# A change to a kernel

A Trainium2 kernel in raw Bass. Each change is traced through the code before it is run; then its result is given, and at the end why.

## The inputs

From the reference program:

~~~python
kernel_name = 'mk_gnn_preln_d2_gnn_r8_5d7da8'
~~~

The reference program's inputs, by name, type and shape:

~~~text
x: float32 [6250, 512]
src: int32 [100000]
dst: int32 [100000]
edge_attr_4: float32 [100000, 4]
edge_attr_8: float32 [100000, 8]
L0_gnn_W0: float32 [512, 512]
L0_gnn_b0: float32 [512]
L0_gnn_lw0: float32 [512, 512]
L0_gnn_lb0: float32 [512]
L0_gnn_g0: float32 [512]
L0_gnn_be0: float32 [512]
L0_gnn_W1: float32 [512, 512]
L0_gnn_b1: float32 [512]
L0_gnn_lw1: float32 [512, 512]
L0_gnn_lb1: float32 [512]
L0_gnn_g1: float32 [512]
L0_gnn_be1: float32 [512]
L0_gnn_pw: float32 [512, 512]
L0_gnn_pb: float32 [512]
L1_gnn_W_up0: float32 [128, 128]
L1_gnn_W_up1: float32 [128, 128]
L1_gnn_W_mlp1: float32 [8, 64]
L1_gnn_W_mlp2: float32 [64, 64]
L1_gnn_W_mlp3: float32 [64, 64]
L1_gnn_W_mlp4: float32 [64, 512]
L1_gnn_W_out0: float32 [256, 128]
L1_gnn_W_out1: float32 [256, 128]
~~~

## The kernel

This version passes the check below. Parts that the changes do not touch are left out, as marked.

~~~python
from contextlib import ExitStack
import concourse.bass as bass
from concourse import mybir
P = 128
N, D, E = 6250, 512, 100000
NW = (N + P - 1) // P
NPAD = NW * P
TAIL = N - (NW - 1) * P
NT = 784
NG = NT // 2
NB = 8
NK = 6
PADW = 8
# ... lines 14 to 20 stand in the diff
RB = 8
EPS = 1e-5
SILU_2MOM = 1.679177
AVG = 10.0
ALU = mybir.AluOpType
ACT = mybir.ActivationFunctionType
F32 = mybir.dt.float32
BF16 = mybir.dt.bfloat16
F16 = mybir.dt.float16
I32 = mybir.dt.int32
X = mybir.AxisListType.X
def build(nc, a, out):
    with ExitStack() as ctx:
        def sb(name, shape, dt=F32):
            return ctx.enter_context(nc.sbuf_tensor(name, shape, dt))
        def sem(name):
            return ctx.enter_context(nc.semaphore(name))
        def dram(name, shape, dt=F32):
            return nc.dram_tensor(name, shape, dt).ap()
        hid_d = dram("hid_d", (NG, P, P))
        tab_d = [dram("tab0_d", (NPAD, 2 * D), F16), dram("tab1_d", (NPAD, 2 * D), F16)]
        r0_d = dram("r0_d", (NPAD, D))
        hl_d = [dram("hl0_d", (NPAD, D)), dram("hl1_d", (NPAD, D))]
        x1_d = dram("x1_d", (NPAD, D))
        up_d = dram("up_d", (NPAD, D))
        ext_d = dram("ext_d", (2, NG))
        rng_d = dram("rng_d", (NW, 2), I32)
        ps = ctx.enter_context(nc.psum_tensor("bank", [P, 8, D], F32))
        bank = [ps[:, i, :] for i in range(8)]
        src_i = sb("src_i", [P, NT + BT], I32)
        dst_f = sb("dst_f", [P, NT])
        y_t = sb("y_t", [P, NT * 4])
        ident = sb("ident", [P, P])
        iota = sb("iota", [P, P])
        iota_w = sb("iota_w", [P, P])
        iota_s = sb("iota_s", [P, P])
        zeros = sb("zeros", [P, D], BF16)
        eps = sb("eps", [P, 1])
        rdeg = sb("rdeg", [P, NW])
        dinv = sb("dinv", [P, NW])
        rng = sb("rng", [P, 2 * NW], I32)
        rngb = sb("rngb", [P, 2, NW + PADW], I32)
        apart = sb("apart", [P, NW])
        dup = sb("dup", [P, 2, NW])
        dse = sb("dse", [P, 2, NW])
        dsq = sb("dsq", [P, NW])
        bound = sb("bound", [P, 2, 8])
        dense_w = sb("dense_w", [P, 5, KC, D])
        W = {k: dense_w[:, i, :, :] for i, k in enumerate(("W0", "lw0", "W1", "lw1", "pw"))}
        wup = sb("wup", [P, 2, P])
        w1 = sb("w1", [2 * RB, P])
        w2 = sb("w2", [P, P])
        w3 = sb("w3", [P, P])
        w4 = sb("w4", [P, D])
        wo = sb("wo", [P, 4, P])
        bia = {k: sb("v_" + k, [P, D]) for k in ("b1", "lb1", "g1", "be1", "pb")}
# ... lines 77 to 86 left out
        dst_g = ring[0:NG // 4, 5 * NT:5 * NT + 1024].bitcast(I32)
# ... lines 88 to 90 left out
        ext = sb("ext", [NG // 4, 2, 4])
# ... lines 92 to 130 left out
        extb = tout[0:NW, :, :].rearrange("p b n -> p (b n)").bitcast(F32)[:, 0:2 * NG].rearrange("p (a g) -> p a g", a=2)
        asc, asc_i, rtmp, rtmp2 = (t[0:NW, 0:NG] for t in (xw, x1, uo, xs))
# ... lines 133 to 169 left out
        first = (0, NG // 8, NG // 4)
        def peeled(eng, stages):
            depth = max(d for d, _ in stages)
            for w in range(depth + 1):
                for d, f in stages:
                    if w - d >= 0:
                        f(w - d)
            with eng.Fori(depth + 1, NW) as w:
                for d, f in stages:
                    f(w - d)
            for w in range(NW, NW + depth):
                for d, f in stages:
                    if w - d < NW:
                        f(w - d)
        def tiles(eng, stages):
            depth = max(d for d, _ in stages)
            first = depth + depth % 2 + 2
# ... lines 187 to 190 left out
            for tile in range(first):
                at(tile)
            with eng.Fori(first // 2, NW // 2) as j:
# ... lines 194 to 198 left out
        def before(eng, sm, tile, back=2):
            if not isinstance(tile, int) or tile >= back:
                eng.wait_ge(sm, tile - (back - 1))
        def after(eng, sm, w, per=1):
            if isinstance(w, int):
# ... lines 204 to 207 left out
        def looped(eng, body, n):
            body(0)
            with eng.Fori(1, n) as i:
                body(i)
        def rows(t, w):
            return t[w * P:(w + 1) * P, :] if isinstance(w, int) else t[bass.ds(w * P, P), :]
        def col(t, w):
            return t[:, w:w + 1] if isinstance(w, int) else t[:, bass.ds(w, 1)]
        def packed(eng, k, w, bits, top, least):
            at = rngb[0:1, k, w:w + 1] if isinstance(w, int) else rngb[0:1, k, bass.ds(w, 1)]
            both = eng.value_load(at, min_val=0, max_val=(top << bits) + top)
            lo = eng.snap(both & ((1 << bits) - 1)).with_bounds(min_val=0, max_val=top - least)
            return lo, eng.snap(both >> bits).with_bounds(min_val=least, max_val=top)
        def window_range(eng, w):
            return packed(eng, 1, w, 9, NG, MINV)
        def block_range(eng, w):
            return packed(eng, 0, w, 8, NT // BT, 1)
        def pick(eng, sel, lo, hi, body):
            if hi - lo == 1:
                body(lo)
                return
            mid = (lo + hi) // 2
            with eng.If(sel < mid):
                pick(eng, sel, lo, mid, body)
            with eng.Else():
                pick(eng, sel, mid, hi, body)
        def over_windows(eng, window):
            window(0)
            with eng.Fori(1, NW - 1) as w:
                window(w)
            window(NW - 1)
        def over_sets(eng, window):
            window(0, 0)
            with eng.Fori(0, NW // 2 - 1) as j:
# ... lines 242 to 260 left out
        def sums(w, h):
            if isinstance(w, int):
# ... lines 263 to 270 left out
        def _(sp):
# ... lines 272 to 292 left out
            sp.dma_start(extb[:, :, :], ext_d.rearrange("(o a) g -> o a g", o=1).broadcast_to([NW, 2, NG])).then_inc(s_extld, 16)
            def load_x(tile, q, b):
                before(sp, n_h, tile)
                if isinstance(tile, int) and tile == NW - 1:
                    sp.dma_start(xin[0:TAIL, b, :], a["x"][N - TAIL:N, :]).then_inc(x_in[b], 16)
                else:
                    sp.dma_start(xin[:, b, :], rows(a["x"], tile)).then_inc(x_in[b], 16)
            def store_table(tile, q, b):
                sp.wait_ge(n_out, tile + 1)
                sp.dma_start(rows(tab_d[0], tile), tout[:, b, :]).then_inc(t_st[b], 16)
                sp.wait_ge(n_hl, tile + 1)
                sp.dma_start(rows(hl_d[0], tile), hl_out[b][:, :]).then_inc(hl_st[b], 16)
            sp.wait_ge(s_rcol, 1)
            sp.dma_start(rng_d, rcol_i[:, :]).then_inc(s_rst, 16)
            sp.wait_ge(s_rst, 16)
            sp.dma_start(rng[:, :], rng_d.rearrange("(o w) k -> o (w k)", o=1).broadcast_to([P, 2 * NW])).then_inc(s_rld, 16)
            tiles(sp, [(0, load_x), (8, store_table)])
            for b in range(2):
                sp.wait_ge(t_st[b], 16 * (NW // 2 + 1 - b))
                sp.wait_ge(hl_st[b], 16 * (NW // 2 + 1 - b))
            for L in range(2):
                S = G[L]
                def load_hl(w, S=S, L=L):
                    after(sp, S["y_read"], w)
                    sp.dma_start(hlw[:, :], rows(hl_d[L], w)).then_inc(S["hl_in"], 16)
                def store_r(w, S=S):
                    sp.wait_ge(S["relu_done"], w + 1)
                    sp.dma_start(rows(r0_d, w), r[:, :]).then_inc(S["r_stored"], 16)
                def store_tab(w, S=S):
                    sp.wait_ge(S["tab_ready"], w + 1)
                    sp.dma_start(rows(tab_d[1], w), tout[:, 0, :]).then_inc(S["tab_stored"], 16)
                def store_hl(w, S=S):
                    sp.wait_ge(S["hl_ready"], w + 1)
                    sp.dma_start(rows(hl_d[1], w), agg[:, :]).then_inc(S["hl_stored"], 16)
                def load_r0(w, S=S):
                    after(sp, S["xs_ready"], w)
                    sp.dma_start(r0w[:, :], rows(r0_d, w)).then_inc(S["r0_in"], 16)
                def load_x(w, S=S):
                    after(sp, S["x1_ready"], w)
                    if isinstance(w, int) and w == NW - 1:
                        sp.dma_start(xw[0:TAIL, :], a["x"][N - TAIL:N, :]).then_inc(S["x_in"], 16)
                    else:
                        sp.dma_start(xw[:, :], rows(a["x"], w)).then_inc(S["x_in"], 16)
                def store_x1(w, S=S):
                    sp.wait_ge(S["x1_ready"], w + 1)
                    sp.dma_start(rows(x1_d, w), x1[:, :]).then_inc(S["x1_stored"], 16)
                def store_up(w, S=S):
                    sp.wait_ge(S["up_ready"], w + 1)
                    sp.dma_start(rows(up_d, w), uo[:, :]).then_inc(S["up_stored"], 16)
                if L == 0:
                    peeled(sp, [(0, load_hl), (1, store_r), (3, store_tab), (3, store_hl)])
                    sp.wait_ge(S["r_stored"], 16 * NW)
                    sp.wait_ge(S["tab_stored"], 16 * NW)
                    sp.wait_ge(S["hl_stored"], 16 * NW)
                else:
                    peeled(sp, [(0, load_hl), (0, load_r0), (2, load_x), (3, store_x1), (4, store_up)])
                    sp.wait_ge(S["x1_stored"], 16 * NW)
                    sp.wait_ge(S["up_stored"], 16 * NW)
            sp.wait_ge(hid_out, 16 * (NG // 4))
            c = sp.alloc_register("sp_tp_count")
# ... lines 353 to 358 stand in the diff
                        sp.wait_ge(M["w_done"], n)
                        sp.reg_add(c, c, 1)
                        sp.dma_start(hid[:, b, :], hid_d[bass.ds(g, 1), :, :].rearrange("g p e -> p (g e)")).then_inc(
                            M["hid_in"][b], 16)
                    pick(sp, sp.snap(n % 2), 0, 2, load)
            def load_x1(w):
                after(sp, M["out_ready"], w)
                sp.dma_start(xw[:, :], rows(x1_d, w)).then_inc(M["x1_in"], 16)
            def store_out(w):
                sp.wait_ge(M["out_ready"], w + 1)
                if isinstance(w, int) and w == NW - 1:
# ... lines 370 to 376 stand in the diff
            g_.iota(iota_i[:, :], [[1, P]], base=0, channel_multiplier=0).then_inc(s_cst, 1)
            g_.iota(pid_i[:, :], [[1, 1]], base=0, channel_multiplier=1).then_inc(s_cst, 1)
            g_.iota(asc_i[:, :], [[1, NG]], base=1, channel_multiplier=0).then_inc(s_cst, 1)
            g_.iota(wlo_i[:, :], [[1, 1]], base=0, channel_multiplier=P).then_inc(s_cst, 1)
            g_.memset(eps[:, :], EPS).then_inc(s_cst, 1)
            g_.memset(zeros[:, :], 0.0).then_inc(s_cst, 1)
            g_.memset(src_i[:, NT:], 0).then_inc(s_cst, 1)
            g_.memset(ones, 1.0).then_inc(s_cst, 1)
            g_.memset(w1[:, :], 0.0).then_inc(s_wz, 1)
            g_.memset(w2[:, :], 0.0).then_inc(s_wz, 1)
            g_.memset(w3[:, :], 0.0).then_inc(s_wz, 1)
            def affine(tile, q, b):
                g_.wait_ge(n_t, tile + 1)
                g_.tensor_tensor(tn[:, b, :], tn[:, b, :], bia["g0"][:, :], ALU.mult)
                g_.drain()
                before(g_, n_tr, tile)
                g_.tensor_tensor(t32[:, b, :], tn[:, b, :], bia["be0"][:, :], ALU.add).then_inc(n_g, 1)
            tiles(g_, [(0, affine)])
            def gathers(S, table, name, buffers, ring_v, idx_t):
                c = g_.alloc_register(f"pool_{name}_count")
                g_.reg_mov(c, 1)
                def body(w):
                    lo, hi = window_range(g_, w)
                    with g_.Fori(lo, hi) as g:
                        n = g_.snap(c)
                        landed = g_.snap((n + (buffers - 1 - LAG)) // buffers * 32)
                        g_.wait_ge(S["u_used"], n)
                        def gather(b):
                            g_.tensor_copy(idx_t[:, b, :], src_i[:, bass.ds(g * 2, 2)]).then_inc(S["idx_ready"], 1)
                            g_.wait_ge(S["idx_ready"], c)
                            g_.reg_add(c, c, 1)
                            for k in range(2):
                                g_.indirect_dma_start(ring_v[:, b, k, :], None, table,
                                                      bass.IndirectOffsetOnAxis(idx_t[:, b, k:k + 1], 0)).then_inc(S["got"][b], 16)
                            with g_.If(n > LAG):
                                g_.wait_ge(S["got"][(b - LAG) % buffers], landed)
                                g_.nop().then_inc(S["arrived"], 1)
                        pick(g_, g_.snap(n % buffers), 0, buffers, gather)
                peeled(g_, [(0, body)])
                total = g_.snap(c)
                for b in range(buffers):
                    g_.wait_ge(S["got"][b], g_.snap((total - 1 + (buffers - b) % buffers) // buffers * 32))
                g_.nop().then_inc(S["arrived"], LAG)
            def gathers_ahead(S, table, name):
                g, hi, w = (g_.alloc_register(f"pool_{name}_{k}") for k in ("block", "end", "next"))
                c = g_.alloc_register(f"pool_{name}_count")
                g_.reg_mov(c, 1)
                total = g_.value_load(rngb[0:1, 1, NW + PADW - 1:NW + PADW], min_val=NW, max_val=NW * (NT // BT))
                turns = g_.snap((total + (NK - 1)) // NK).with_bounds(min_val=2, max_val=NW * (NT // BT))
                lo_0, hi_0 = block_range(g_, 0)
                g_.reg_mov(g, lo_0)
                g_.reg_mov(hi, hi_0)
                g_.reg_mov(w, 1)
                g_.tensor_copy(idx_b[:, 1, :], src_i[:, bass.ds(g_.snap(lo_0 * BT), BT)]).then_inc(S["idx_ready"], 1)
                def advance():
                    at = g_.snap(w).with_bounds(min_val=1, max_val=NW + PADW - 2)
                    lo, end = packed(g_, 0, at, 8, NT // BT + 1, 1)
                    inside = g_.snap((g_.snap(g) + 1 - g_.snap(hi)) >> 31)
                    g_.reg_mov(g, lo + (g_.snap(g) + 1 - lo) * inside)
                    g_.reg_mov(hi, end + (g_.snap(hi) - end) * inside)
                    g_.reg_mov(w, g_.snap(w) + 1 - inside)
                    return g_.snap(g_.snap(g) * BT).with_bounds(min_val=0, max_val=NT)
                def gather(j, b):
# ... lines 440 to 450 left out
                    if not isinstance(j, int) or b > 0:
# ... lines 452 to 456 left out
                with g_.Fori(1, turns) as j:
# ... lines 458 to 475 left out
        def _(ac):
# ... lines 477 to 520 left out
            for L in range(2):
# ... lines 522 to 562 left out
                def act1(i):
                    ac.wait_ge(m1, i + 1)
                    if not isinstance(i, int) or i > 0:
                        ac.wait_ge(m2, i)
                    ac.activation(hA[:, 0, :], bank[4][:, :], ACT.Silu).then_inc(a1, 1)
                def act2(i):
                    ac.wait_ge(m2, i + 1)
                    if not isinstance(i, int) or i > 0:
                        ac.wait_ge(m3, i)
                    ac.activation(hB[:, 0, :], bank[5][:, :], ACT.Silu).then_inc(a2, 1)
                def act3(i):
                    ac.wait_ge(m3, i + 1)
                    to = hC[:, i % 2, :] if isinstance(i, int) else hC[:, bass.ds(i % 2, 1), :].rearrange("p b n -> p (b n)")
                    ac.activation(to, bank[6][:, :], ACT.Silu).then_inc(a3, 1)
                def load_ef(i):
                    if not isinstance(i, int) or i > 1:
                        ac.wait_ge(ef_in, i * 16)
                        ac.wait_ge(m1, i - 1)
                    to = ef[:, i % 2, :] if isinstance(i, int) else ef[:, bass.ds(i % 2, 1), :].rearrange("p b n -> p (b n)")
                    ac.dma_start(to, a["ef_t"][:, bass.ds(i * D, D)]).then_inc(ef_in, 16)
                def store_hid(i):
                    ac.wait_ge(a3, i + 1)
                    if not isinstance(i, int) or i > 0:
                        ac.wait_ge(hid_out, i * 16)
                    of = hC[:, i % 2, :] if isinstance(i, int) else hC[:, bass.ds(i % 2, 1), :].rearrange("p b n -> p (b n)")
# ... lines 588 to 590 left out
                ac.reg_mov(c, first[L] + 1)
                def radial(w, c=c, L=L):
                    lo, hi = block_range(ac, w)
                    with ac.Fori(lo, hi) as g:
                        n = ac.snap(c)
                        with ac.If(n < first[L + 1] - 3):
# ... lines 597 to 602 left out
                i = first[L]
# ... lines 604 to 614 left out
                if L == 0:
                    peeled(ac, [(1, relu_r), (3, high), (2, copy_at), (0, radial), (1, std), (1, scaled)])
                else:
                    peeled(ac, [(1, relu_r), (2, copy_xT), (4, copy_hT), (0, radial), (3, std), (3, relu_h), (4, up_out)])
                i = first[L + 1] - 1
                act3(i - 2)
                act2(i - 1)
                act1(i)
                store_hid(i - 2)
                act3(i - 1)
                act2(i)
                store_hid(i - 1)
                act3(i)
                store_hid(i)
            c = ac.alloc_register("act_tp_count")
            ac.reg_mov(c, 1)
            ac.wait_ge(hid_out, 16 * (NG // 4))
            ac.nop().then_inc(M["p2"], 1)
            lo_r, hi_r = ac.alloc_register("act_tp_lo"), ac.alloc_register("act_tp_hi")
            def weigh(g):
                n = ac.snap(c)
                u = ring_u[:, bass.ds(ac.snap(n % NU), 1), :, :].rearrange("p b k n -> p (b k) n")
                def pair(b):
                    ac.wait_ge(M["u_used"], n + (NU - 2))
                    ac.copy(yg[:, b, :], y_t[:, bass.ds(g * 8, 8)])
                    ac.drain()
                    ac.wait_ge(M["arrived"], n)
                    for k in range(2):
                        ins = ac.mul(q0[:, b, k, :], u[:, k, P:2 * P], yg[:, b, 4 * k + 1:4 * k + 2])
                    ins.then_inc(M["q0"], 1)
                    ac.wait_ge(M["t2"], n)
                    ac.wait_ge(M["seg_done"], n)
                    for k in range(2):
                        for m in range(3):
                            ac.mul(msg[:, b, k, 1, P + m * P:2 * P + m * P], t2[:, b, k, :],
                                   yg[:, b, 4 * k + 1 + m:4 * k + 2 + m])
                    for k in range(2):
                        ins = ac.mul(oh0[:, b, k, :], oh[:, b, k, :], yg[:, b, 4 * k:4 * k + 1])
                    ins.then_inc(M["p2"], 1)
                    ac.reg_add(c, c, 1)
                pick(ac, ac.snap(n % 2), 0, 2, pair)
            def next_range(w):
                lo, hi = window_range(ac, w)
                ac.reg_mov(lo_r, lo)
                ac.reg_mov(hi_r, hi)
            def keep_a(w, behind=0):
                ac.wait_ge(M["seg_done"], ac.snap(c) + (1 - behind))
                after(ac, M["turned"], w)
                ac.copy(mA[:, :], sums(w, 0)).then_inc(M["mA"], 1)
            def copy_mT(w):
                times = ac.snap(turned_r)
                after(ac, M["o_done"], w)
                ac.wait_ge(M["turned"], times)
                ac.reg_add(turned_r, turned_r, 1)
                ac.copy(mT[:, 0:4, :], sums(w, 0).rearrange("p (c n) -> p c n", c=4)).then_inc(M["mT_a"], 1)
            def window(w):
                lo, hi = ac.snap(lo_r), ac.snap(hi_r)
                if not isinstance(w, int) or w > 0:
# ... lines 673 to 682 stand in the diff
                    weigh(g)
            turned_r = ac.alloc_register("act_tp_turned")
            ac.reg_mov(turned_r, 1)
            next_range(0)
            over_windows(ac, window)
            keep_a(NW - 1)
            copy_mT(NW - 1)
        @block.vector
        def _(ve):
            ve.wait_ge(s_edge, 64)
            ve.tensor_scalar(hi_i[:, :], dst_i[:, :], 7, None, ALU.arith_shift_right)
            ve.tensor_scalar(lo_i[:, :], dst_i[:, :], 127, None, ALU.bitwise_and)
            ve.tensor_copy(dst_f[:, :], dst_i[:, :])
            for h in range(2):
                dg = dst_g[:, :].rearrange("p (q e) -> p q e", q=4)
                ve.tensor_reduce(ext[:, h, :], dg, X, ALU.min if h == 0 else ALU.max)
            ve.drain()
            ve.nop().then_inc(s_gext, 1)
            ve.tensor_copy(hi_f[:, :], hi_i[:, :])
            ve.tensor_copy(lo_f[:, :], lo_i[:, :])
            ve.wait_ge(s_cst, 8)
            ve.tensor_copy(iota[:, :], iota_i[:, :])
            ve.tensor_copy(pid[:, :], pid_i[:, :])
            ve.tensor_copy(asc[:, :], asc_i[:, :])
            ve.tensor_copy(wlo[:, :], wlo_i[:, :])
            ve.drain()
            ve.tensor_scalar(ident[:, :], iota[:, :], pid[:, 0:1], None, ALU.is_equal)
            ve.wait_ge(s_small, 16 * (len(bia) + 4 + 6 + 8))
            ve.tensor_tensor(bia["b0"][:, :], bia["b0"][:, :], bia["lb0"][:, :], ALU.add)
            ve.tensor_tensor(bia["b1"][:, :], bia["b1"][:, :], bia["lb1"][:, :], ALU.add)
            ve.tensor_copy(iota_t[:, :, :], iota[:, :].unsqueeze(2).broadcast_to([P, P, 8]))
            ve.drain()
            def degree_onehots(j):
                for b in range(2):
                    if not isinstance(j, int):
                        ve.wait_ge(oh_used, j * 2 - 1 + b)
                    at = bass.ds((j * 2 + b) * 8, 8)
                    ve.tensor_tensor(ohl[:, b, :, :], iota_t[:, :, :], lo_f[:, at].unsqueeze(1).broadcast_to([P, P, 8]),
                                     ALU.is_equal)
                    ve.tensor_tensor(ohh[:, b, :, :], iota_t[:, 0:NW, :], hi_f[:, at].unsqueeze(1).broadcast_to([P, NW, 8]),
                                     ALU.is_equal).then_inc(oh_rdy, 1)
            looped(ve, degree_onehots, NT // 16)
            ve.wait_ge(s_extld, 16)
            ve.tensor_scalar(rcol[:, 4:5], wlo[:, :], float(P), None, ALU.add)
            ve.tensor_scalar(rtmp[:, :], asc[:, :], -1.0, float(NG + 1), ALU.mult, ALU.add)
            ve.drain()
            ve.scalar_tensor_tensor(out=rtmp2[:, :], in0=extb[:, 1, :], scalar=wlo[:, 0:1], in1=rtmp[:, :],
                                    op0=ALU.is_ge, op1=ALU.mult)
            ve.drain()
            ve.tensor_reduce(rcol[:, 5:6], rtmp2[:, :], X, ALU.max)
            ve.drain()
            ve.tensor_scalar(rcol[:, 6:7], rcol[:, 5:6], -1.0, float(NG), ALU.mult, ALU.add)
            ve.scalar_tensor_tensor(out=rtmp2[:, :], in0=extb[:, 0, :], scalar=rcol[:, 4:5], in1=asc[:, :],
                                    op0=ALU.is_lt, op1=ALU.mult)
            ve.drain()
            ve.tensor_scalar(rcol[:, 0:1], rcol[:, 6:7], float(NG - MINV), None, ALU.min)
            ve.tensor_reduce(rcol[:, 5:6], rtmp2[:, :], X, ALU.max)
            ve.drain()
            ve.scalar_tensor_tensor(out=rcol[:, 1:2], in0=rcol[:, 0:1], scalar=float(MINV), in1=rcol[:, 5:6],
# ... lines 742 to 854 left out
            for L in range(2):
# ... lines 856 to 859 left out
                def onehots(w, S=S, c=c, end=end):
                    lo, hi = block_range(ve, w)
# ... lines 862 to 868 left out
                    if not isinstance(w, int) or w > 0:
# ... lines 870 to 874 left out
                    ve.reg_mov(end, hi - 1)
                    with ve.Fori(lo, hi) as g:
# ... lines 877 to 923 left out
                if L == 0:
                    peeled(ve, [(1, layer_out), (0, onehots), (3, low), (1, second_norm)])
                else:
                    peeled(ve, [(1, layer_out), (0, onehots), (1, project_in), (3, residual)])
# ... lines 928 to 933 left out
            lo_r, hi_r = ve.alloc_register("dve_tp_lo"), ve.alloc_register("dve_tp_hi")
            def messages(g):
                n = ve.snap(c)
                u = ring_u[:, bass.ds(ve.snap(n % NU), 1), :, :].rearrange("p b k n -> p (b k) n")
                def pair(b):
                    w = w_bank[b]
                    ve.wait_ge(M["seg_done"], n)
                    ve.tensor_tensor(oh[:, b, :, :], iota_w[:, :].unsqueeze(1).broadcast_to([P, 2, P]),
                                     dst_f[:, bass.ds(g * 2, 2)].unsqueeze(2).broadcast_to([P, 2, P]), ALU.is_equal)
                    ve.wait_ge(M["arrived"], n)
                    ve.wait_ge(M["w_done"], n + 2)
                    ve.tensor_tensor(t2[:, b, :, :], w[:, :, 2 * P:3 * P], u[:, :, 0:P], ALU.mult).then_inc(M["t2"], 1)
                    ve.tensor_tensor(msg[:, b, :, 0, 0:P], w[:, :, 0:P], u[:, :, 0:P], ALU.mult)
                    ve.wait_ge(M["q0"], n)
                    for k in range(2):
                        ve.scalar_tensor_tensor(out=q1[:, k, :], in0=u[:, k, 2 * P:3 * P],
                                                scalar=yg[:, b, 4 * k + 2:4 * k + 3],
                                                in1=q0[:, b, k, :], op0=ALU.mult, op1=ALU.add)
                    ve.drain()
                    for k in range(2):
                        ve.scalar_tensor_tensor(out=q2[:, k, :], in0=u[:, k, 3 * P:4 * P],
                                                scalar=yg[:, b, 4 * k + 3:4 * k + 4],
                                                in1=q1[:, k, :], op0=ALU.mult, op1=ALU.add)
                    for k in range(2):
                        ve.tensor_tensor(msg[:, b, k, 0, P:].rearrange("p (m u) -> p m u", m=3),
                                         w[:, k, P:2 * P].unsqueeze(1).broadcast_to([P, 3, P]),
                                         u[:, k, P:4 * P].rearrange("p (m u) -> p m u", m=3), ALU.mult)
                    ve.drain()
                    ve.tensor_tensor(msg[:, b, :, 1, 0:P], q2[:, :, :], w[:, :, 3 * P:4 * P], ALU.mult).then_inc(M["u_used"], 1)
                    ve.reg_add(c, c, 1)
                pick(ve, ve.snap(n % 2), 0, 2, pair)
            def next_range(w):
                lo, hi = window_range(ve, w)
                ve.reg_mov(lo_r, lo)
                ve.reg_mov(hi_r, hi)
            def keep_b(w, behind=0):
                ve.wait_ge(M["seg_done"], ve.snap(c) + (1 - behind))
                after(ve, M["turned"], w)
                ve.tensor_copy(mB[:, :], sums(w, 1)).then_inc(M["mB"], 1)
            def copy_mT(w):
                times = ve.snap(turned_r)
                after(ve, M["o_done"], w)
                ve.wait_ge(M["turned"], times)
                ve.reg_add(turned_r, turned_r, 1)
                ve.tensor_copy(mT[:, 4:8, :], sums(w, 1).rearrange("p (c n) -> p c n", c=4)).then_inc(M["mT_b"], 1)
            def finish(w):
                ve.wait_ge(M["x1_in"], (w + 1) * 16)
                ve.wait_ge(M["o_done"], w + 1)
                after(ve, M["stored"], w, 16)
                ve.tensor_tensor(x1[:, 0:P], xw[:, 0:P], sums(w, 0)[:, 0:P], ALU.add)
                ve.tensor_tensor(x1[:, P:].rearrange("p (v m) -> p v m", m=3), xw[:, P:].rearrange("p (v m) -> p v m", m=3),
                                 sums(w, 0)[:, P:].rearrange("p (m v) -> p v m", m=3), ALU.add).then_inc(M["out_ready"], 1)
            def window(w):
                lo, hi = ve.snap(lo_r), ve.snap(hi_r)
                if not isinstance(w, int) or w > 0:
# ... lines 989 to 998 stand in the diff
                    messages(g)
                ve.drain()
                ve.tensor_scalar(iota_w[:, :], iota_w[:, :], float(P), None, ALU.add)
                if not isinstance(w, int) or w > 0:
                    finish(w - 1)
                ve.drain()
            turned_r = ve.alloc_register("dve_tp_turned")
            ve.reg_mov(turned_r, 1)
            next_range(0)
            ve.drain()
            over_windows(ve, window)
            keep_b(NW - 1)
            copy_mT(NW - 1)
            finish(NW - 1)
        @block.tensor
        def _(pe):
            pe.wait_ge(s_wsc, 1)
            def touch(t, n, start):
                return pe.matmul(t, zeros[:, 0:P], zeros[:, 0:n], start=start, stop=not start, skip_group_check=True)
            def degrees(j, b):
                pe.wait_ge(oh_rdy, j * 2 + 1 + b)
                for t in range(8):
                    ins = pe.matmul(bank[6][:, 0:NW], ohl[:, b, :, t], ohh[:, b, :, t], start=False, stop=False,
                                    skip_group_check=True)
                ins.then_inc(oh_used, 1)
            def histogram(j):
                degrees(j, 0)
                degrees(j, 1)
            touch(bank[6][:, 0:NW], NW, True)
            looped(pe, histogram, NT // 16)
            touch(bank[6][:, 0:NW], NW, False).then_inc(deg_sum, 1)
            for L in range(2):
                pe.wait_ge(sq_ready, L + 1)
                for i in range(KC):
                    ins = pe.matmul(bank[7 - 2 * L][:, :], ones, wsq[:, i, :], start=(i == 0), stop=(i == KC - 1))
                ins.then_inc(sq_sum, 1)
            pe.wait_ge(deg_ready, 1)
            def turn_tile(tile, q, b):
                pe.wait_ge(n_g, tile + 1)
                before(pe, n_ht, tile)
                for i in range(4):
                    ins = pe.transpose(bank[b][:, i * P:(i + 1) * P], t32[:, b, i * P:(i + 1) * P], ident[:, :])
                ins.then_inc(n_tr, 1)
            def project_tile(tile, q, b):
                pe.wait_ge(n_ht, tile + 1)
                before(pe, n_out, tile)
                before(pe, n_hl, tile)
                for i in range(4):
                    pe.matmul(bank[2 + b][:, :], AT[:, b * 4 + i, :], W["W0"][:, i, :], start=(i == 0), stop=(i == 3))
                for i in range(4):
                    ins = pe.matmul(bank[4 + b][:, :], AT[:, b * 4 + i, :], W["lw0"][:, i, :], start=(i == 0),
                                    stop=(i == 3))
                ins.then_inc(n_mm, 1)
            tiles(pe, [(0, turn_tile), (1, project_tile)])
            pe.wait_ge(n_hl, NW)
            pe.wait_ge(s_blocks, 1)
            for L in range(2):
# ... lines 1056 to 1062 left out
                def layer1(i):
                    pe.wait_ge(ef_in, (max(i, 1) + 1) * 16 if isinstance(i, int) else i * 16 + 16)
                    if not isinstance(i, int) or i > 0:
                        pe.wait_ge(a1, i)
                    at = ef[:, i % 2, :] if isinstance(i, int) else ef[:, bass.ds(i % 2, 1), :].rearrange("p b n -> p (b n)")
                    pe.matmul(bank[4][:, :], w1[:, :], at, start=True, stop=True).then_inc(m1, 1)
                def layer2(i):
                    pe.wait_ge(a1, i + 1)
                    if not isinstance(i, int) or i > 0:
                        pe.wait_ge(a2, i)
                    pe.matmul(bank[5][:, :], w2[:, :], hA[:, 0, :], start=True, stop=True).then_inc(m2, 1)
                def layer3(i):
                    pe.wait_ge(a2, i + 1)
                    if not isinstance(i, int) or i > 0:
                        pe.wait_ge(a3, i)
                    pe.matmul(bank[6][:, :], w3[:, :], hB[:, 0, :], start=True, stop=True).then_inc(m3, 1)
                def edge_sum(w, S=S, L=L, c=c, v_r=v_r):
                    lo, hi = block_range(pe, w)
                    after(pe, S["y_read"], w)
                    def visit(slot, at, first):
                        for k in range(BT):
                            for h in range(2):
                                ins = pe.matmul(bank[0][:, :],
                                                ohp_b[:, bass.ds(at, 1), k, :].rearrange("p b n -> p (b n)"),
                                                ring_b[:, bass.ds(slot, 1), k, h, :].rearrange("p b n -> p (b n)"),
                                                start=(first and k == 0 and h == 0), stop=False, skip_group_check=True)
                                if k == 0 and h == 0 and not first:
# ... lines 1090 to 1092 left out
                    if not isinstance(w, int) or w > 0:
# ... lines 1094 to 1099 left out
                    with pe.Fori(lo, hi) as g:
# ... lines 1101 to 1105 left out
                        with pe.If(n < first[L + 1] - first[L] - 3):
                            i = pe.snap(n + first[L])
# ... lines 1108 to 1150 left out
                    ins.then_inc(S["up_done"], 1)
                i = first[L]
                layer1(i)
                layer2(i)
                layer1(i + 1)
                layer3(i)
                layer2(i + 1)
                layer1(i + 2)
                if L == 0:
                    peeled(pe, [(2, turn), (0, edge_sum), (2, dense), (3, lambda w: None)])
                else:
                    peeled(pe, [(2, turn_xs), (4, turn_h), (0, edge_sum), (2, project), (4, up)])
                i = first[L + 1] - 1
                layer3(i - 2)
                layer2(i - 1)
                layer1(i)
                layer3(i - 1)
                layer2(i)
                layer3(i)
                pe.wait_ge(a3, first[L + 1])
            c = pe.alloc_register("pe_tp_count")
            pe.reg_mov(c, 1)
            pe.wait_ge(G[1]["up_ready"], NW)
            pe.wait_ge(G[1]["y_read"], NW)
            pe.wait_ge(G[1]["x1_ready"], NW)
            pe.nop().then_inc(M["w_done"], 2)
            pe.nop().then_inc(M["seg_done"], 2)
            def edge_weights(n, b):
                pe.wait_ge(M["hid_in"][b], 16 if isinstance(n, int) else pe.snap((n + 1) // 2 * 16))
                if not isinstance(n, int):
                    pe.wait_ge(M["u_used"], n + (NU - 2))
                for k in range(2):
                    ins = pe.matmul(w_bank[b][:, k, :], hid[k * HID:(k + 1) * HID, b, :],
                                    w4[k * HID:(k + 1) * HID, :], start=True, stop=True)
                ins.then_inc(M["w_done"], 1)
            def sum_pair(n, b, p, first):
                pe.wait_ge(M["u_used"], n + NU)
                pe.wait_ge(M["p2"], n + 1)
                for k in range(2):
                    for h in range(2):
                        ins = pe.matmul(sums(p, h), (oh0, oh)[h][:, b, k, :], msg[:, b, k, h, :], start=(first and k == 0),
                                        stop=False, skip_group_check=True)
                ins.then_inc(M["seg_done"], 1)
            def turn_m(w, p):
                pe.wait_ge(M["mA"], w + 1)
                pe.wait_ge(M["mB"], w + 1)
                for i in range(8):
                    sr = (mA if i < 4 else mB)[:, (i % 4) * P:(i % 4 + 1) * P]
                    ins = pe.transpose(sums(p, i // 4)[:, (i % 4) * P:(i % 4 + 1) * P], sr, ident[:, :])
                ins.then_inc(M["turned"], 1)
            def out_product(w, p):
                pe.wait_ge(M["mT_a"], w + 1)
                pe.wait_ge(M["mT_b"], w + 1)
                for i in range(4):
                    first, second = (0, 4) if i == 0 else (4 + i, i)
                    o = sums(p, 0)[:, i * P:(i + 1) * P]
# ... lines 1207 to 1218 stand in the diff
                lo, hi = window_range(pe, w)
                if not isinstance(w, int) or w > 1:
                    pe.wait_ge(M["out_ready"], w - 1)
                step(p, first=True)
# ... lines 1223 to 1240 stand in the diff
            turn_m(NW - 1, 0)
            out_product(NW - 1, 0)
_SHORT = {"W0": "L0_gnn_W0", "b0": "L0_gnn_b0", "lb0": "L0_gnn_lb0", "g0": "L0_gnn_g0", "be0": "L0_gnn_be0",
          "W1": "L0_gnn_W1", "b1": "L0_gnn_b1", "lb1": "L0_gnn_lb1", "g1": "L0_gnn_g1", "be1": "L0_gnn_be1",
          "pb": "L0_gnn_pb", "W_up0": "L1_gnn_W_up0", "W_up1": "L1_gnn_W_up1", "W_mlp1": "L1_gnn_W_mlp1",
          "W_mlp2": "L1_gnn_W_mlp2", "W_mlp3": "L1_gnn_W_mlp3", "W_mlp4": "L1_gnn_W_mlp4",
          "W_out0": "L1_gnn_W_out0", "W_out1": "L1_gnn_W_out1", "x": "x"}
def kernel(**inputs):
    import numpy as _np
    import concourse.bacc as _bacc
    from concourse import mybir as _mybir
    from concourse.bass_utils import run_bass_kernel_spmd as _run
    nc = _bacc.Bacc("TRN2", target_bir_lowering=False, num_devices=1)
    laid = {k: _np.asarray(inputs[v]) for k, v in _SHORT.items()}
    for k, v in (("lw0", "L0_gnn_lw0"), ("lw1", "L0_gnn_lw1"), ("pw", "L0_gnn_pw")):
        laid[k] = _np.asarray(inputs[v]).T
    pad = NT * P - E
    src, dst = _np.asarray(inputs["src"]), _np.asarray(inputs["dst"])
    ea, ef = _np.asarray(inputs["edge_attr_4"]), _np.asarray(inputs["edge_attr_8"])
    laid["src_t"] = _np.pad(src, (0, pad)).reshape(NT, P).T
    laid["dst_t"] = _np.pad(dst, (0, pad), constant_values=-1).reshape(NT, P).T
    laid["dst_g"] = _np.pad(dst, (0, pad), mode="edge").reshape(NG // 4, 4 * 256)
    laid["ea_t"] = _np.pad(ea, ((0, pad), (0, 0))).reshape(NT, P, 4).transpose(1, 0, 2).reshape(P, NT * 4)
    laid["ef_t"] = (_np.pad(ef, ((0, pad), (0, 0))).reshape(NG, 2, P, RB).transpose(1, 3, 0, 2)
                    .reshape(2 * RB, NG * P))
    arrays, args = {}, {}
    for name, v in laid.items():
        v = _np.ascontiguousarray(v)
        arrays[f"in_{name}_dram"] = v
        args[name] = nc.dram_tensor(f"in_{name}_dram", v.shape, _mybir.dt.from_np(v.dtype), kind="ExternalInput").ap()
    out = nc.dram_tensor("out_0_dram", (N, D), _mybir.dt.float32, kind="ExternalOutput").ap()
    build(nc, args, out)
    r = _run(nc, [arrays], core_ids=[0])
    return r.results[0]["out_0_dram"]
~~~

## The check

Each version is built for the chip and then run in the instruction-level simulator with its race detector on. The run must end, and the outputs must be finite and agree with the reference within bounds. A version can fail by a data race, a semaphore race, a deadlock, NaN or inf, wrong values, a read of memory that it has not written, or a refusal by the build. The simulator fills memory that was never written with NaN and refuses most reads of bytes that still belong to an earlier tile.

## Change 1, to the kernel above

~~~diff
--- before.py
+++ after.py
@@ -14,7 +14,7 @@
 NV = 4
 BT = 4
 LAG = 1
-MINV = 7
+MINV = 4
 NU = 4
 KC = D // P
 HID = 64
@@ -353,6 +353,11 @@
             sp.reg_mov(c, 1)
             def hidden(w):
                 lo, hi = window_range(sp, w)
+                some(lo, hi)
+            def two_more(w):
+                if isinstance(w, int) and w == NW - 1:
+                    some(NG - 2, NG)
+            def some(lo, hi):
                 with sp.Fori(lo, hi) as g:
                     n = sp.snap(c)
                     def load(b):
@@ -370,7 +375,7 @@
                     sp.dma_start(out[N - TAIL:N, :], x1[0:TAIL, :]).then_inc(M["stored"], 16)
                 else:
                     sp.dma_start(rows(out, w), x1[:, :]).then_inc(M["stored"], 16)
-            peeled(sp, [(0, hidden), (2, store_out), (1, load_x1)])
+            peeled(sp, [(0, hidden), (1, two_more), (2, store_out), (1, load_x1)])
             sp.wait_ge(M["stored"], 16 * NW)
         @block.gpsimd
         def _(g_):
@@ -673,10 +678,9 @@
                     with ac.Fori(lo, lo + 2) as g:
                         weigh(g)
                     keep_a(w - 1, 2)
-                    with ac.Fori(lo + 2, lo + 4) as g:
-                        weigh(g)
+                    weigh(ac.snap(lo + 2))
                     copy_mT(w - 1)
-                    lo = ac.snap(lo + 4)
+                    lo = ac.snap(lo + 3)
                 if not isinstance(w, int) or w < NW - 1:
                     next_range(w + 1)
                 with ac.Fori(lo, hi) as g:
@@ -989,10 +993,9 @@
                     with ve.Fori(lo, lo + 2) as g:
                         messages(g)
                     keep_b(w - 1, 2)
-                    with ve.Fori(lo + 2, lo + 4) as g:
-                        messages(g)
+                    messages(ve.snap(lo + 2))
                     copy_mT(w - 1)
-                    lo = ve.snap(lo + 4)
+                    lo = ve.snap(lo + 3)
                 if not isinstance(w, int) or w < NW - 1:
                     next_range(w + 1)
                 with ve.Fori(lo, hi) as g:
@@ -1207,12 +1210,11 @@
                     pe.matmul(o, mT[:, first, :], wo[:, 0 if i == 0 else 2, :], start=True, stop=False)
                     ins = pe.matmul(o, mT[:, second, :], wo[:, 1 if i == 0 else 3, :], start=False, stop=True)
                 ins.then_inc(M["o_done"], 1)
-            def step(p, ahead=True, first=False):
+            def step(p, first=False):
                 n = pe.snap(c)
                 def one(b):
                     sum_pair(n, b, p, first)
-                    if ahead:
-                        edge_weights(n + 2, b)
+                    edge_weights(n + 2, b)
                 pick(pe, pe.snap(n % 2), 0, 2, one)
                 pe.reg_add(c, c, 1)
             def window(w, p):
@@ -1223,18 +1225,11 @@
                 step(p)
                 if not isinstance(w, int) or w > 0:
                     turn_m(w - 1, 1 - p)
-                with pe.Fori(lo + 2, lo + 4) as g:
-                    step(p)
+                step(p)
                 if not isinstance(w, int) or w > 0:
                     out_product(w - 1, 1 - p)
-                if not isinstance(w, int) or w < NW - 1:
-                    with pe.Fori(lo + 4, hi) as g:
-                        step(p)
-                else:
-                    with pe.Fori(lo + 4, hi - 2) as g:
-                        step(p)
-                    step(p, ahead=False)
-                    step(p, ahead=False)
+                with pe.Fori(lo + 3, hi) as g:
+                    step(p)
             edge_weights(1, 1)
             edge_weights(2, 0)
             over_sets(pe, window)
~~~

### Trace

1. The diff, in order.
   - `MINV = 7` becomes 4. It touches `window_range` (`least`), the `rcol` clamp and the minimum pairs per window.
   - SP: the body of `hidden` moves to `some(lo, hi)`. `two_more` loads pairs NG-2 and NG-1 once more into `hid`, on `M["hid_in"]`, paced by `M["w_done"]`.
   - SP: the `peeled` list gains `(1, two_more)` ahead of `store_out` and `load_x1`.
   - ACT: two `weigh` calls between `keep_a` and `copy_mT` become one, and the remaining loop starts at lo+3.
   - DVE: the same for `messages`, `keep_b` and `copy_mT`.
   - PE: `step` loses `ahead`, so every step issues `edge_weights(n + 2, b)`.
   - PE: one step between `turn_m` and `out_product`, then `Fori(lo + 3, hi)`. The special last window goes.

2. Do the engines still visit the same pairs? PE does two steps, `turn_m`, one step, `out_product`, then lo+3 to hi: hi-lo steps in all. ACT and DVE for w>0 do lo, lo+1, a keep, lo+2, `copy_mT`, then lo+3 to hi. For w=0 they run lo to hi and PE still runs 3+(hi-lo-3). SP and Pool loop lo to hi. With at least 4 pairs the tail has at least one trip, so the counts match in every window.

3. Is the range data still valid at 4? The clamp is `min(…, NG - MINV)`, so lo ≤ 388, and the end starts from lo+MINV ≤ 392 = NG. `packed` uses 9 bits (511) with top 392. NW = 49 windows cover 128 nodes each, on average about 2048 edges or 8 pairs of 256. MINV only adds pairs beyond the true range, whose `is_equal` against `iota_w` is zero. Fewer such pairs do not change the sums. The end of the `rcol` computation is left out; the printed start takes the constant symbolically.

4. Does `keep_a(w - 1, 2)` wait for the right pair? Call the first pairs of the window s1, s2, s3, s4. After two weighs c = s3. The wait is `seg_done >= c - 1 = s3 - 1`. `seg_done` starts at 2 and pair n makes it n+2, so the value marks pair s3-3 = s1-1, the last pair of window w-1. That is exact; `keep_b` is the same.

5. Can the shorter interleave block? PE `turn_m(w-1)` needs `mA` and `mB`, produced after s1 and s2 are weighed, without s3. `weigh(s3)` waits `seg_done >= s3` (pair s1 summed), `t2 >= s3` (DVE messages s3) and `u_used >= s3+2`, an earlier message. DVE messages s3 waits `seg_done >= s3`, `w_done >= s3+2` (edge_weights(s3), issued in step s1) and `q0 >= s3`, which ACT posts before its own `t2` wait. PE's s3 needs `p2 >= s3+1` from `weigh(s3)`, and `u_used >= s3+NU` from messages s3; neither is behind `copy_mT`. `copy_mT` needs `turned`, before s3 on PE. `out_product` then needs `mT_a` and `mT_b`. Nothing on PE before `out_product` asks for s4, which ACT and DVE reach only after `copy_mT`. No cycle arises here; leaving two steps on PE against one elsewhere would have made one, but all three were changed alike.

6. Are the accumulator banks safe in a 4-pair window? Window w writes set p; `turn_m` and `out_product` write set 1-p. `turn_m` waits `mA`/`mB`, so the kept sums have been read. `out_product` waits `mT_a`/`mT_b`, so the transposes have been read. `finish(w-1)` reads the result after `o_done >= w`. Window w+1 starts set 1-p only after `out_ready >= w`, which is `finish(w-1)`. All are semaphores, none depends on window length.

7. Can SP's order stall PE with short windows? Iteration w does `hidden(w)`, `store_out(w-2)`, `load_x1(w-1)`. The last two need `out_ready >= w-1`, that is `finish(w-2)`, at the end of DVE window w-1. For a 4-pair window w, steps 3 and 4 of PE need the first two loads of `hidden(w+1)`, issued after that `finish(w-2)`. DVE reaches it using PE window w-1 and the weights of that window, and SP's `load_x1(w-2)` and `store_out(w-3)` from iteration w-1. Those weights come from `hidden(w-1)`, but steps 3 and 4 of window w-1 on PE also need loads of `hidden(w)`, reached after `finish(w-3)`. Each link points to an earlier window, so the chain ends.

8. Are the two extra loads paced safely? Let T be the total pairs; after `hidden(NW-1)`, c = T+1. Load n waits `w_done >= n`. `w_done` starts at 2, so n means edge_weights(n-2), the last reader of `hid[:, n % 2, :]`, is complete. T+1 waits for edge_weights(T-1) in step T-3, T+2 for edge_weights(T) in step T-2. The prior load on that `hid_in[b]` was waited for by edge_weights(n-2), so the increments do not mix.

9. Does the count match on PE? Steps T-1 and T issue edge_weights(T+1) and edge_weights(T+2). The wait is `(n + 1) // 2 * 16`: odd n is load number (n+1)/2 of buffer 1, even n is number n/2 of buffer 0. The extra loads are exactly those. `two_more` fires once, at epilogue w = 49 where w-1 = 48 is an int; traced values fail the `isinstance` test.

10. Does `two_more` deadlock ahead of `store_out(47)` and `load_x1(48)`? It needs step T-2 of the last window. That window's start needs `out_ready >= 47`, `finish(46)`, whose `x1_in` comes from `load_x1(46)` in iteration 47 and whose `stored` comes from `store_out(45)` in the same iteration. DVE's `finish(47)` comes after all messages of window 48 and needs `load_x1(47)` and `store_out(46)`, both issued in iteration 48. So T-2 does not wait on what SP has behind `two_more`.

11. Do the extra weights clash in PSUM? edge_weights(n+2) waits `u_used >= n + NU`, met when messages n, the previous reader of `w_bank[b]`, has ended: its last read of `w` carries the increment. Earlier DVE reads precede a drain. The Trainium skill makes any two engines in one bank and quadrant an error, and this wait separates them. The extra products are never read; the source pairs in `hid_d` are in range and were stored before SP passed `hid_out >= 16 * (NG // 4)`.

12. Are the new indices legal? `weigh(ac.snap(lo + 2))` slices `y_t` at (lo+2)*8 ≤ 3120, 8 wide, ending 3128 of 3136. DVE slices `dst_f` at 780+2 of 784. A register-derived start replaces a loop variable derived from the same lo, so no tighter limit is visible. `lo = snap(lo + 3)` is taken before `next_range` rewrites `lo_r`. `some` is defined before `peeled` calls `hidden`. PE already calls `step` outside a loop in this window. Line widths, operands and memories are unchanged.

13. Weighing: no fault was found. The riskiest access is the reload of `hid` for T+1 and T+2, closed by `sp.wait_ge(M["w_done"], n)` together with the wait on `hid_in` in `edge_weights`. The residual doubt is the builder's treatment of the snapped lo+2 and the omitted lines. The forecast is a pass.

Verdict before the run: it passes the check (chance of passing: 87 in 100).

### Result

The version passed the check. It also gave the right result on a Trainium2 chip.

## Why change 1 passed

A near version deadlocked:

~~~text
DeadlockException: Deadlock detected!
simulate(): machine quiescent with 5 timeline(s) still parked — deadlock:
  The program has branches, so an instruction said to be still to come may never run.
  Core 0: PE is stuck at I-12506 (EventSemaphore, just before kernel.py:1185): tp_hidden_in1 (Sem232) is 3520 and must be >= 3536. Everything found on this core that adds to it has run; SP I-581 (DMACopy, kernel.py:365) is the last in program order.
[cut]
~~~

From that version to this one:

~~~diff
--- before.py
+++ after.py
@@ -355,6 +355,7 @@
                 lo, hi = window_range(sp, w)
                 some(lo, hi)
+            def two_more(w):
                 if isinstance(w, int) and w == NW - 1:
-                    some(hi - 2, hi)
+                    some(NG - 2, NG)
             def some(lo, hi):
                 with sp.Fori(lo, hi) as g:
@@ -375,5 +376,5 @@
                 else:
                     sp.dma_start(rows(out, w), x1[:, :]).then_inc(M["stored"], 16)
-            peeled(sp, [(0, hidden), (2, store_out), (1, load_x1)])
+            peeled(sp, [(0, hidden), (1, two_more), (2, store_out), (1, load_x1)])
             sp.wait_ge(M["stored"], 16 * NW)
         @block.gpsimd
~~~

The riskiest part is the supply of two surplus loads. Every PE step now issues `edge_weights(n + 2, b)`, so with T pairs PE waits on `hid_in` for loads T+1 and T+2, which no window's own range supplies.

The rule comes from the code of `peeled`. A stage of depth d sees plain integers only in the first `depth + 1` trips and in the epilogue. With depth 2, `with eng.Fori(depth + 1, NW) as w:` covers w = 3 to 48, so `hidden` at depth 0 never gets the integer 48.

In the near version the guard `if isinstance(w, int) and w == NW - 1:` stood inside `hidden`. It was false for the loop register, so `some(hi - 2, hi)` was never emitted. The message fits: `tp_hidden_in1` is 3520 = 220 × 16 and PE wants 3536 = 221 × 16, which is `edge_weights` of pair 441. That makes T likely 440, and everything that adds to the semaphore had run.

`(1, two_more)` puts the guard at depth 1. At epilogue w = 49 it receives the integer 48 and loads pairs NG-2 and NG-1. They come before `store_out(47)` and `load_x1(48)` on SP, but step T-2 of PE needs neither, and `w_done >= n` keeps the `hid` buffers safe.

The trace in hindsight. The forecast was right. Step 9 decided it: it finds that `two_more` fires at epilogue w = 49, where 48 is an integer, and that "traced values fail the `isinstance` test", which is what broke the near version. Steps 8 and 10 close the pacing and order of the two loads. One side remark is false: step 5 says that two steps on PE against one elsewhere would have made a cycle, but `copy_mT(w - 1)` waits only for `turned`, which PE posts before s3, and for an earlier window's `o_done`, so `weigh` and `messages` of s4 could still run and feed PE's s4 ahead of `out_product`. The forecast does not rest on that remark. Step 3 rested partly on a left-out line: the operators after `scalar=float(MINV)` are not printed. The pass in the simulator and the right result on the chip settle that range code for these inputs, and also step 13's doubt about the builder accepting the snapped `lo + 2`.

To carry over. When a special case for the last window is guarded by `isinstance(w, int)`, check at which depth its stage sits in the pipelining helper: here a stage of depth 0 sees the last window only as a loop register. Then count the waits against the loads actually emitted.
